# A change to a kernel

A Trainium2 kernel in raw Bass. Each change is traced through the code before it is run; then its result is given, and at the end why.

## The inputs

From the reference program:

~~~python
kernel_name = 'mk_decoder_preln_d1_seqx_r4_ad7e61'
~~~

The reference program's inputs, by name, type and shape:

~~~text
x: float32 [8, 256, 512]
ctx_2048: float32 [8, 256, 512]
L0_attn_Wq: float32 [512, 512]
L0_attn_bq: float32 [512]
L0_attn_Wk: float32 [512, 512]
L0_attn_bk: float32 [512]
L0_attn_Wv: float32 [512, 512]
L0_attn_bv: float32 [512]
L0_attn_Wo: float32 [512, 512]
L0_attn_bo: float32 [512]
L0_xattn_ssm_kernel: float32 [32, 512]
L0_xattn_D: float32 [32]
L0_ffn_Wr: float32 [512, 12]
L0_ffn_br: float32 [12]
L0_ffn_w1: float32 [12, 512, 1280]
L0_ffn_b1: float32 [12, 1280]
L0_ffn_w2: float32 [12, 1280, 512]
L0_ffn_b2: float32 [12, 512]
L0_ffn_Wp1: float32 [512, 256]
L0_ffn_bp1: float32 [256]
L0_ffn_Wp2: float32 [256, 1]
L0_ffn_bp2: float32 [1]
~~~

## The kernel

This version passes the check below. Parts that the changes do not touch are left out, as marked.

~~~python
from contextlib import ExitStack
import concourse.bass as bass
from concourse import mybir
# ... lines 4 to 9 stand in the diff
AX_X = mybir.AxisListType.X
P = 128
B, S, D = 8, 256, 512
KD = D // P
TPB = S // P
NT = B * TPB
HEADS = 16
HD = D // HEADS
START, RECENT = 26, 64
NK = START + RECENT
SCALE = float(HD) ** -0.5
# ... lines 21 to 27 left out
YE = (WRAP + CH) * ND
NKV = 4
QE = 2 * CH
KPAD = 640
E, TOPK = 12, 3
FF = 1280
KF = FF // P
NTILE = NT * TOPK + E
TRASH = NT * P
WS = KD * FF + KF * D
WC = 512
# ... lines 39 to 44 stand in the diff
C_IOTA = C_ONE + P
C_ROPE = C_IOTA + P
C_LOW = C_ROPE + 3 * HD
C_TOK = C_LOW + E * E
C_TRASH = C_TOK + NT
HALVES = 2
BH = B // HALVES
C_GRP = C_TRASH + 1
NCONST = C_GRP + 2 * BH - 1
def view(ap, off, dims):
    return bass.AP(tensor=ap.tensor, offset=ap.offset + off, ap=[ap.ap[0]] + [list(d) for d in dims])
def bc(ap, n):
    return bass.AP(tensor=ap.tensor, offset=ap.offset, ap=[list(d) for d in ap.ap] + [[0, n]])
class Steps:
    def __init__(self, eng, sem, base=0):
        self.eng, self.sem, self.base, self.n = eng, sem, base, 0
    def do(self, ins):
        self.n += 1
        ins.then_inc(self.sem, 1)
        self.eng.wait_ge(self.sem, self.base + self.n)
def attention(nc, xs, cst, x, wqT, wkT, wvT, woT, bq, bk, bv, bo, consts, stats1):
    with ExitStack() as ctx:
        def sb(name, shape, dt=F32):
            return ctx.enter_context(nc.sbuf_tensor(name, shape, dt))
        def psum(name, shape):
            return ctx.enter_context(nc.psum_tensor(name, shape, F32))
        def sem(name):
            return ctx.enter_context(nc.semaphore(name))
# ... lines 73 to 134 left out
        block = ctx.enter_context(nc.Block())
        @block.sync
        def _(sp):
            xt = x.rearrange("b (t p) d -> p (b t) d", p=P)
            for i in range(4):
                sp.dma_start(xs[:, 4 * i:4 * i + 4, :], xt[:, 4 * i:4 * i + 4, :]).then_inc(x_in[i], 16)
            for w, src, s in ((wq, wqT, wq_in), (wk, wkT, wk_in), (wv, wvT, wv_in), (wo, woT, wo_in)):
                sp.dma_start(w[:].rearrange("p (k n) -> p k n", k=KD),
                             src.rearrange("(k p) n -> p k n", p=P)).then_inc(s, 16)
        @block.scalar
        def _(act):
            act.dma_start(cst[:], consts).then_inc(c_in, 16)
# ... lines 147 to 152 left out
            def evac(done, n, dst, src):
                act.wait_ge(done, n)
                nc.scalar.activation(dst, src, ACT.Copy).then_inc(t_evac, 1)
            def evac_x(b, t):
                lo, hi, at = ((0, START, 0), (P - RECENT, P, START))[t]
# ... lines 158 to 160 left out
                nc.scalar.activation(xT[:, t], ps, ACT.Copy).then_inc(t_evac, 1)
# ... lines 162 to 174 left out
            def evac_pt(b, t):
                for f in range(2):
                    act.wait_ge(pt_done, 4 * b + 2 * t + f + 1)
                    nc.scalar.activation(view(pT[:], f * 8 * P, [[4 * P, 2], [1, 4 * P]]),
                                         ps_s[0:NK, 2 * f:2 * f + 2], ACT.Copy).then_inc(pt_evac, 1)
            def evac_o(b, t):
                act.wait_ge(pv_done, 2 * b + t + 1)
                nc.scalar.activation(oT[:], ps_o[:], ACT.Copy).then_inc(o_evac, 1)
# ... lines 183 to 207 left out
        def _(pool):
# ... lines 209 to 240 left out
        def _(dve):
# ... lines 242 to 250 left out
            nc.vector.tensor_scalar(rstd[:], mv[:, :, 1], EPS, None, ALU.add).then_inc(var_ready, 1)
# ... lines 252 to 254 left out
            def normalise(b, t):
# ... lines 256 to 258 left out
                nc.vector.tensor_scalar(xn[:, t], xs[:, i], mv[:, i, 0:1], rstd[:, bass.ds(i, 1)],
                                        ALU.subtract, ALU.mult).then_inc(xn_ready, 1)
            def add_bias(b, j, bank):
# ... lines 262 to 270 left out
                nc.vector.tensor_tensor(dst, ps_p[0:n, bank], bias[0:n], ALU.add).then_inc(p_evac, 1)
            def softmax_top(b, t, steps):
                dve.wait_ge(s_done, 2 * b + t + 1)
                for f in range(2):
                    sc = view(ps_s[:], f * 1024, [[512, 2], [NK, 4], [1, NK]])
                    steps.do(nc.vector.tensor_reduce(view(mx[:], 8 * f, [[4, 2], [1, 4]]), sc, AX_X, ALU.max))
                    nc.vector.tensor_scalar(nmx[:, t, 8 * f:8 * f + 8], mx[:, 8 * f:8 * f + 8], -SCALE, None,
                                            ALU.mult).then_inc(nmx_ready, 1)
            def softmax_sum(b, t, steps):
                for f in range(2):
# ... lines 281 to 284 left out
                    nc.vector.tensor_tensor(probs, probs, bc(rd, NK), ALU.mult).then_inc(p_ready, 1)
# ... lines 286 to 325 left out
        def _(pe):
# ... lines 327 to 380 left out
            def p_v(b, t):
# ... lines 382 to 385 left out
                for k in range(KD):
                    for g in range(4):
                        head, at = 4 * k + g, (4 * g + k) * P
# ... lines 389 to 432 left out
def convolution(nc, xs, cst, stats1, res, ctx_rev, taps, diag, kpad):
    with ExitStack() as ctx:
        def sb(name, shape, dt=F32):
            return ctx.enter_context(nc.sbuf_tensor(name, shape, dt))
        def psum(name, shape):
            return ctx.enter_context(nc.psum_tensor(name, shape, F32))
        def sem(name):
            return ctx.enter_context(nc.semaphore(name))
# ... lines 441 to 468 left out
        block = ctx.enter_context(nc.Block())
        @block.sync
        def _(sp):
# ... lines 472 to 477 left out
            def load_toe(h, par, first):
                at = h * KPAD
                if not first:
                    at, n = sp.snap(at), sp.snap(h + 1)
                    sp.wait_ge(conv_done, n)
                sp.dma_start(toe[:, par], bass.AP(tensor=kpad.tensor, offset=at, ap=[[1, P], [1, D]]))\
                    .then_inc(toe_in[par], 16)
            def load_cc(h, par, first):
# ... lines 486 to 489 left out
                sp.dma_start(cc[:, par], bass.AP(tensor=ctx_rev.tensor, offset=row,
                                                 ap=[[LB * B * CE, P], [1, LB * B * CE]])).then_inc(cc_in[par], 16)
# ... lines 492 to 509 left out
        def _(pool):
            pool.sem_inc(kv_ready, 2)
            nc.gpsimd.memset(kp[:], 0.0).then_inc(pad_zero, 1)
            def multiply(h, buf, free):
                pool.wait_ge(cc_in[buf % 2], h * 8 + (16 - 8 * (buf % 2)))
                if free:
                    pool.wait_ge(prod_ready, h)
                c = cc[:, buf % 2]
                nc.gpsimd.tensor_tensor(
                    view(kv[:, buf], 0, [[ND * CH, LB * B], [ND, CH], [1, ND]]),
                    view(c, 0, [[CE, LB * B], [1, CH], [0, ND]]),
                    view(c, 0, [[CE, LB * B], [1, CH], [1, ND]]), ALU.mult).then_inc(kv_ready, 1)
            for h in range(NKV):
                multiply(h, h, h == NKV - 1)
            with pool.Fori(1, SH // NKV) as i:
                for buf in range(NKV):
                    multiply(NKV * i + buf, buf, True)
        @block.scalar
        def _(act):
            act.sem_inc(even_copied, 1)
            act.sem_inc(ye_ready, 2)
            act.wait_ge(var_ready, 1)
            nc.scalar.activation(rstd[:], rstd[:], ACT.Sqrt).then_inc(std_ready, 1)
            with act.Fori(0, B) as b:
                act.wait_ge(xt_done, 2 * b + 1)
                nc.scalar.activation(q_tile(qe, b, 0, 0), ps_tile(ps, 0), ACT.Copy)
                nc.scalar.activation(q_tile(qe, b, 0, CH), ps_tile(ps, 0), ACT.Copy).then_inc(even_copied, 1)
            def evacuate(h, par):
                act.wait_ge(conv_done, h + 3)
                act.wait_ge(prod_ready, h + 1)
                for at, src, n in ((0, (CH - WRAP) * ND, WRAP * ND), (WRAP * ND, 0, CH * ND)):
                    ins = nc.scalar.activation(
                        view(ye[:, par], at, [[B * YE, LB], [YE, B], [1, n]]),
                        view(ps[:], 4 * par * 512 + src, [[512, LB], [CH * ND, B], [1, n]]), ACT.Copy)
                ins.then_inc(ye_ready, 1)
            with act.Fori(0, SH // 2) as i:
                evacuate(2 * i, 0)
                evacuate(2 * i + 1, 1)
        @block.tensor
        def _(pe):
# ... lines 550 to 558 left out
            def convolve(h, buf):
                par = buf % 2
                pe.wait_ge(toe_in[par], h * 8 + (16 - 8 * par))
# ... lines 562 to 575 left out
        def _(dve):
# ... lines 577 to 579 left out
            nc.vector.tensor_tensor(kp[:, P - 1:P], kp[:, P - 1:P], dd[:], ALU.add).then_inc(pad_ready, 1)
# ... lines 581 to 584 left out
            nc.vector.tensor_scalar(rstd[:], mv[:, :, 1], EPS, None, ALU.add).then_inc(var_ready, 1)
            dve.wait_ge(std_ready, 1)
            steps.do(nc.vector.reciprocal(rstd[:], rstd[:]))
            def normalise(b, t, first):
# ... lines 589 to 591 left out
                nc.vector.tensor_scalar(xn[:, t], xs[:, i], mv[:, i, 0:1], rstd[:, bass.ds(i, 1)],
                                        ALU.subtract, ALU.mult).then_inc(xn_ready, 1)
# ... lines 594 to 606 left out
            def contract(h, par):
# ... lines 608 to 620 left out
                nc.vector.tensor_reduce(view(res[:], h * CH, [[S, LB * B], [1, CH]]),
                                        view(o, 0, [lb_o, [CH, CH], [1, CH]]), AX_X, ALU.add).then_inc(res_ready, 1)
# ... lines 623 to 630 left out
def logits_phase(nc, xs, cst, res, prob, wr, br, b1, b1_sb, x2d, xnd, acc):
    with ExitStack() as ctx:
        def sb(name, shape, dt=F32):
            return ctx.enter_context(nc.sbuf_tensor(name, shape, dt))
        def psum(name, shape):
            return ctx.enter_context(nc.psum_tensor(name, shape, F32))
        def sem(name):
            return ctx.enter_context(nc.semaphore(name))
# ... lines 639 to 646 left out
        ps_r = psum("ps_r", [P, 2, 512])
# ... lines 648 to 662 left out
        block = ctx.enter_context(nc.Block())
        @block.sync
        def _(sp):
            sp.dma_start(wr_sb[:].rearrange("p (k e) -> p k e", k=KD), wr.rearrange("(k p) e -> p k e", p=P))\
                .then_inc(small_in, 16)
            sp.dma_start(br_sb[:], br.partition_broadcast(P)).then_inc(small_in, 16)
            sp.dma_start(b1_sb[:], b1).then_inc(small_in, 16)
            def store(b, t, dram, src, ready, out):
                at = sp.snap((2 * b + t) * (P * D))
                n = sp.snap(2 * b + t + 1)
                sp.wait_ge(ready, n)
                sp.dma_start(bass.AP(tensor=dram.tensor, offset=at, ap=[[D, P], [1, D]]), src)\
                    .then_inc(out, 16)
            x2t = x2d.rearrange("(t p) d -> p t d", p=P)
            for i in range(4):
                sp.wait_ge(x2_ready, 4 * i + 4)
                sp.dma_start(x2t[:, 4 * i:4 * i + 4], xs[:, 4 * i:4 * i + 4]).then_inc(x2_out, 16)
            with sp.Fori(0, B) as b:
                for t in range(TPB):
                    store(b, t, xnd, xn[:, t], xn_ready, xn_out[t])
            sp.wait_ge(x2_out, 16 * 4)
            sp.wait_ge(xn_out[0], 16 * B)
            sp.wait_ge(xn_out[1], 16 * B)
            sp.wait_ge(small_in, 48)
        @block.gpsimd
        def _(pool):
            nc.gpsimd.memset(zeros[:], 0.0).then_inc(zeroed, 1)
            pool.wait_ge(zeroed, 1)
            pool.dma_start(acc.rearrange("(t p) d -> p t d", p=P), view(zeros[:], 0, [[0, NT + 1], [1, D]]))\
                .then_inc(acc_out, 16)
            pool.wait_ge(acc_out, 16)
        @block.scalar
        def _(act):
            act.sem_inc(xt_evac, 2)
            act.wait_ge(var_ready, 1)
            nc.scalar.activation(rstd[:], rstd[:], ACT.Sqrt).then_inc(std_ready, 1)
            def evacuate(b, t):
                act.wait_ge(xt_done, 2 * b + t + 1)
                act.wait_ge(logit_done, 2 * b + t + 1)
                nc.scalar.activation(xT[:, t], ps_x[:, t], ACT.Copy).then_inc(xt_evac, 1)
            with act.Fori(0, B) as b:
                evacuate(b, 0)
                evacuate(b, 1)
        @block.tensor
        def _(pe):
            ident = cst[:, C_ID:C_ID + P]
            pe.sem_inc(logit_done, 2)
            for i in range(NT):
                if i > 1:
                    pe.wait_ge(x2_ready, i - 1)
                for l in range(LB):
                    at = (l * B + i // TPB) * S + i % TPB * P
                    last = nc.tensor.transpose(ps_r[:, i % 2, l * P:(l + 1) * P], res[:, at:at + P], ident)
# ... lines 716 to 735 left out
        @block.vector
        def _(dve):
# ... lines 738 to 741 left out
            def add_conv(b, t):
                i = 2 * b + t
                dve.wait_ge(rt_done, i + 1)
                v.tensor_tensor(xs[:, i], xs[:, i], ps_r[:, t], ALU.add).then_inc(x2_ready, 1)
# ... lines 746 to 754 left out
            v.tensor_scalar(rstd[:], mv[:, :, 1], EPS, None, ALU.add).then_inc(var_ready, 1)
            dve.wait_ge(std_ready, 1)
            do(v.reciprocal(rstd[:], rstd[:]))
            def normalise(b, t, first):
# ... lines 759 to 762 left out
                v.tensor_scalar(xn[:, t], xs[:, i], mv[:, i, 0:1], rstd[:, bass.ds(i, 1)],
                                ALU.subtract, ALU.mult).then_inc(xn_ready, 1)
            def take_logits(b, t):
                dve.wait_ge(logit_done, 2 * b + t + 3)
                v.tensor_tensor(prob[:, 2 * b + t], ps_l[:, t, 0:E], br_sb[:], ALU.add).then_inc(logit_read, 1)
            normalise(0, 0, True)
            normalise(0, 1, True)
            dve.wait_ge(small_in, 48)
            with dve.Fori(0, B - 1) as b:
                normalise(b + 1, 0, False)
                normalise(b + 1, 1, False)
                take_logits(b, 0)
                take_logits(b, 1)
# ... lines 776 to 782 stand in the diff
            return ctx.enter_context(nc.sbuf_tensor(name, shape, dt))
        def psum(name, shape):
            return ctx.enter_context(nc.psum_tensor(name, shape, F32))
        def sem(name):
            return ctx.enter_context(nc.semaphore(name))
        TE = NT * E
        ex = sb("ex", [P, NT, E])
        rank = sb("rank", [P, NT, E])
# ... lines 791 to 805 stand in the diff
        dve_step = sem("dve_step_r")
        exp_in, exp_out = sem("exp_in"), sem("exp_out")
# ... lines 808 to 840 stand in the diff
            flat = sel[:].rearrange("p t e -> p (t e)")
            nc.tensor.matmul(ps_c[:, 0:TE], cst[:, C_UP:C_UP + P], flat, start=True, stop=True)
            nc.tensor.matmul(ps_m[:, 0:TE], cst[:, C_ONE:C_ONE + P], flat, start=True, stop=True)
            nc.tensor.matmul(ps_m[:, TE:2 * TE], cst[:, C_ONE:C_ONE + P], ew[:].rearrange("p t e -> p (t e)"),
# ... lines 845 to 854 stand in the diff
        def _(dve):
# ... lines 856 to 861 stand in the diff
            dve.wait_ge(exp_out, 1)
            do(v.tensor_reduce(den, ex[:], AX_X, ALU.add))
            do(v.reciprocal(den, den))
            do(v.tensor_tensor(prob[:], ex[:], bc(den, E), ALU.mult))
            gt = view(work[:], 0, [[E * E, NT], [E, E], [1, E]])
            eq = view(work[:], NT * E * E, [[E * E, NT], [E, E], [1, E]])
            other = view(prob[:], 0, [[E, NT], [0, E], [1, E]])
            own = view(prob[:], 0, [[E, NT], [1, E], [0, E]])
            low = view(cst[:], C_LOW, [[0, NT], [E, E], [1, E]])
            v.tensor_tensor(gt, other, own, ALU.is_gt)
            do(v.tensor_tensor(eq, other, own, ALU.is_equal))
            do(v.tensor_tensor(eq, eq, low, ALU.mult))
            do(v.tensor_tensor(gt, gt, eq, ALU.add))
            do(v.tensor_reduce(rank[:], gt, AX_X, ALU.add))
            do(v.tensor_scalar(sel[:], rank[:], float(TOPK), None, ALU.is_lt))
            do(v.tensor_reduce(mx, prob[:], AX_X, ALU.max))
            v.tensor_tensor(ex[:], prob[:], bc(mx, E), ALU.subtract).then_inc(exp_in, 1)
            dve.wait_ge(exp_out, 2)
            do(v.tensor_tensor(ex[:], ex[:], sel[:], ALU.mult))
# ... lines 881 to 892 stand in the diff
            do(v.tensor_tensor(weight, weight, inv, ALU.mult))
            full = view(work[:], 0, [[NT, E], [1, NT]])
            do(v.tensor_scalar(inv, count, 1.0 / P, None, ALU.mult))
            do(v.tensor_tensor(full, bc(inv, NT), view(cst[:], C_IOTA, [[0, E], [1, NT]]), ALU.is_gt))
            do(v.tensor_reduce(ntile, full, AX_X, ALU.add))
            pair = view(work[:], 0, [[E, E], [1, E]])
            do(v.tensor_tensor(pair, view(cst[:], C_LOW, [[E, E], [1, E]]), view(ntile, 0, [[0, E], [1, E]]), ALU.mult))
            do(v.tensor_reduce(tstart, pair, AX_X, ALU.add))
            v.tensor_copy(tstart_i[:], tstart[0:1])
            do(v.tensor_tensor(tend, tstart, ntile, ALU.add))
            tile_e = view(work[:], 0, [[E, NTILE], [1, E]])
            expert, is_e, first = tile_f[:, 0], tile_f[:, 1], tile_f[:, 2]
            do(v.tensor_tensor(tile_e, view(cst[:], C_IOTA, [[1, NTILE], [0, E]]), view(tend, 0, [[0, NTILE], [1, E]]),
                               ALU.is_ge))
            do(v.tensor_reduce(expert, tile_e, AX_X, ALU.add))
            do(v.tensor_scalar(expert, expert, float(E - 1), None, ALU.min))
            v.tensor_copy(eid[:], expert[0:1])
# ... lines 910 to 945 stand in the diff
            do(v.tensor_scalar(expert, expert, trash, None, ALU.add))
# ... lines 947 to 955 stand in the diff
    with ExitStack() as ctx:
        def sb(name, shape, dt=F32):
            return ctx.enter_context(nc.sbuf_tensor(name, shape, dt))
        def psum(name, shape):
            return ctx.enter_context(nc.psum_tensor(name, shape, F32))
        def sem(name):
            return ctx.enter_context(nc.semaphore(name))
        gi = sb("gi", [P, 2], U32)
        si = sb("si", [P, 2], U32)
        tick = sb("tick", [P, 5])
# ... lines 966 to 997 left out
        block = ctx.enter_context(nc.Block())
        def first_tile(eng, e, each):
            return eng.snap(eng.value_load(tstart_i[0:1, bass.ds(e, 1)], min_val=0, max_val=NTILE) * each + 1)
        @block.sync
        def _(sp):
            def load(e, slot):
                n = first_tile(sp, e - 1, 1)
                row = sp.snap(e * D) if not isinstance(e, int) else e * D
                for c in range(NCHUNK):
                    at = sp.snap(e * (P * WS) + c * WC)
                    split = sp.snap(e * NCHUNK + c - NSTAGE + 1)
                    sp.wait_ge(split_done, split)
                    sp.dma_start(stage[:, c % NSTAGE], bass.AP(tensor=wcat.tensor, offset=at, ap=[[WS, P], [1, WC]]))\
                        .then_inc(stage_in[c % NSTAGE], 16)
                sp.wait_ge(y_ready, n)
                sp.dma_start(b2_sb[:, slot], bass.AP(tensor=b2.tensor, offset=row, ap=[[0, P], [1, D]]))\
                    .then_inc(b2_in, 16)
            with sp.Fori(0, E // 2 - 1) as i:
                load(2 * i + 1, 1)
                load(2 * i + 2, 0)
            load(E - 1, 1)
            sp.wait_ge(b2_in, 16 * E)
            sp.wait_ge(y_done, first_tile(sp, E - 1, 1))
            x2t = x2d.rearrange("(t p) d -> p t d", p=P)
            for h in range(HALVES):
                part = slice(h * NT // HALVES, (h + 1) * NT // HALVES)
                sp.dma_start(x2[:, part], x2t[:, part]).then_inc(x2_in, 16)
            sp.wait_ge(x2_in, 16 * HALVES)
        @block.vector
        def _(dve):
            def split(e, c):
# ... lines 1029 to 1038 stand in the diff
                for c in range(N1):
                    split(e, c)
                dve.wait_ge(y_done, first_tile(dve, e - 1, 1))
                nc.vector.tensor_tensor(turn[:], wt[:, 0:1], wt[:, 0:1], ALU.add)
                for c in range(N1, NCHUNK):
                    split(e, c)
                dve.wait_ge(b2_in, 16 * e + 16)
                b2_w = view(b2_sb[:], (e % 2) * D, [[1, D]])
                nc.vector.tensor_tensor(b2_w, b2_w, view(wexp[:], e, [[0, D]]), ALU.mult).then_inc(b2_ready, 1)
        @block.gpsimd
        def _(pool):
# ... lines 1050 to 1052 left out
            def settle(k):
                nc.gpsimd.tensor_tensor(tick[:, k:k + 1], wt[:, 0:1], wt[:, 0:1], ALU.add)
            def gather(i, par):
                nc.gpsimd.tensor_copy(gi[:, par:par + 1], gidx[:, bass.ds(i, 1)]).then_inc(gi_ready, 1)
                pool.wait_ge(gi_ready, i + 1)
                settle(0)
                pool.indirect_dma_start(xg[:, par], None, xnd,
                                        bass.IndirectOffsetOnAxis(ap=gi[:, par:par + 1], axis=0))\
                    .then_inc(g_in[par], 16)
            def x_lo(i):
                pool.wait_ge(xh_ready, i + 2)
                nc.gpsimd.tensor_tensor(xl[:], xf[:], xh[:].bitcast(F32), ALU.subtract).then_inc(xl_ready, 1)
            def h_lo(i):
                pool.wait_ge(hh_ready, i + 1)
                nc.gpsimd.tensor_tensor(hl[:], h[:], hh[:].bitcast(F32), ALU.subtract).then_inc(hl_ready, 1)
            def result(i, par, later):
                e = pool.value_load(eid[0:1, bass.ds(i, 1)], min_val=0, max_val=E - 1)
                pool.wait_ge(b2_ready, e + 1)
                settle(1)
                pool.wait_ge(y_evac, i + 2)
                nc.gpsimd.tensor_tensor(y[:, par], y[:, par], view(b2_sb[:], (e % 2) * D, [[1, D]]), ALU.add)\
                    .then_inc(y_ready, 1)
                nc.gpsimd.tensor_copy(si[:, par:par + 1], sidx[:, bass.ds(i, 1)]).then_inc(si_ready, 1)
# ... lines 1076 to 1082 left out
                pool.indirect_dma_start(acc, bass.IndirectOffsetOnAxis(ap=si[:, par:par + 1], axis=0),
                                        y[:, par], None, compute_op=ALU.add).then_inc(added, 16)
            def tile(i, par, gather_next=True, x_next=True, later=True):
                h_lo(i)
                if gather_next:
                    pool.wait_ge(x_done, i + 2)
                    gather(i + 3, 1 - par)
                if x_next:
                    x_lo(i + 2)
                result(i, par, later)
# ... lines 1093 to 1100 left out
            with pool.Fori(1, NTILE // 2 - 2) as j:
                tile(2 * j, 0)
                tile(2 * j + 1, 1)
            for i in range(NTILE - 4, NTILE):
                tile(i, i % 2, i + 3 < NTILE, i + 2 < NTILE)
            pool.wait_ge(added, 16 * NTILE)
        @block.scalar
        def _(act):
# ... lines 1109 to 1111 left out
            def evac_x(i):
                act.wait_ge(x_done, i + 1)
                act.wait_ge(xl_ready, i + 1)
                nc.scalar.activation(xf[:], ps_x[:], ACT.Copy)
                nc.scalar.activation(xh[:], ps_x[:], ACT.Copy).then_inc(xh_ready, 1)
            def evac_h(i):
                act.wait_ge(hl_ready, i + 1)
                for c, (lo, hi) in enumerate(CHUNKS):
                    act.wait_ge(h_done, 3 * i + c + 2)
                    nc.scalar.activation(h[:, lo:hi], ps_h[:, c, 0:hi - lo], ACT.Copy).then_inc(h_evac, 1)
            def hidden(i):
                e = act.value_load(eid[0:1, bass.ds(i, 1)], min_val=0, max_val=E - 1)
                nc.scalar.activation(b1_now[:], b1_sb[:, bass.ds(e * KF, KF)], ACT.Copy).then_inc(b1_ready, 1)
# ... lines 1125 to 1131 left out
                nc.scalar.activation(hh[:], h[:], ACT.Copy).then_inc(hh_ready, 1)
            def evac_y(i, par, later):
# ... lines 1134 to 1136 left out
                nc.scalar.activation(y[:, par], ps_y[:], ACT.Copy, scale=wt[:, bass.ds(i, 1)]).then_inc(y_evac, 1)
# ... lines 1138 to 1155 left out
        def _(pe):
# ... lines 1157 to 1161 left out
            def x_t(i, j, par):
                pe.wait_ge(g_in[par], 16 * j + 16)
# ... lines 1164 to 1169 left out
            def first_product(i, e, first):
                pe.wait_ge(split_done, e * NCHUNK + N1)
# ... lines 1172 to 1193 left out
            def second_product(i, e):
                pe.wait_ge(split_done, e * NCHUNK + NCHUNK)
# ... lines 1196 to 1221 left out
def finish(nc, cst, x2, x2_in, acc, wp1, bp1, wp2, bp2, out):
    PH = wp1.shape[1]
    KP = PH // P
    with ExitStack() as ctx:
        def sb(name, shape, dt=F32):
            return ctx.enter_context(nc.sbuf_tensor(name, shape, dt))
        def psum(name):
            return ctx.enter_context(nc.psum_tensor(name, [P, HALVES, 512], F32))
        def sem(name):
            return ctx.enter_context(nc.semaphore(name))
# ... lines 1232 to 1247 left out
        z_done, z_ready, e_ready, step, gated, stored = (
            sem(n) for n in ("z_done", "z_ready", "e_ready", "step_e", "gated", "stored"))
        block = ctx.enter_context(nc.Block())
        @block.sync
        def _(sp):
            src = acc.rearrange("(t p) d -> p t d", p=P)
            for b in range(B):
                sp.dma_start(o[:, TPB * b:TPB * (b + 1)], src[:, TPB * b:TPB * (b + 1)]).then_inc(o_in[b], 16)
            dst = out.rearrange("b (t p) d -> p (b t) d", p=P)
            for b in range(B):
                sp.wait_ge(gated, TPB * (b + 1))
                sp.dma_start(dst[:, TPB * b:TPB * (b + 1)], o[:, TPB * b:TPB * (b + 1)]).then_inc(stored, 16)
            sp.wait_ge(stored, 16 * B)
        @block.scalar
        def _(act):
            act.dma_start(bp1_sb[:], bp1).then_inc(small_in, 16)
            act.dma_start(wp2_sb[:], wp2).then_inc(small_in, 16)
            act.dma_start(bp2_sb[:], bp2.partition_broadcast(P)).then_inc(small_in, 16)
            act.dma_start(wp1_sb[:], wp1.rearrange("(k p) n -> p k n", p=P)).then_inc(small_in, 16)
            for h in range(HALVES):
                act.wait_ge(pooled_done, h + 1)
                if h:
                    act.wait_ge(pt_done, h)
                nc.scalar.activation(pooled[:], ps_pool[0:BH, h], ACT.Copy, scale=1.0 / S).then_inc(pooled_ready, 1)
                act.wait_ge(pt_done, h + 1)
                nc.scalar.activation(pooled_t[:, h], ps_pt[:, h, 0:KD * BH], ACT.Copy).then_inc(pt_ready, 1)
                act.wait_ge(small_in, 64)
                act.wait_ge(hid_done, h + 1)
                for c in range(KP):
                    last = nc.scalar.activation(hid[:, h, c], ps_hid[:, h, c * BH:(c + 1) * BH], ACT.Relu,
                                                bias=bp1_sb[:, c:c + 1])
                last.then_inc(hid_ready, 1)
                act.wait_ge(z_ready, h + 1)
                zh = z[:, h * BH:(h + 1) * BH]
                nc.scalar.activation(zh, zh, ACT.Exp, scale=-1.0).then_inc(e_ready, 1)
        @block.tensor
        def _(pe):
            ident = cst[0:BH, C_ID:C_ID + BH]
            def pool_half(h):
                for b in range(h * BH, (h + 1) * BH):
                    pe.wait_ge(o_in[b], 16)
                    at = C_GRP + BH - 1 - b % BH
                    for t in range(TPB):
                        last = nc.tensor.matmul(ps_pool[0:BH, h], cst[:, at:at + BH], o[:, TPB * b + t],
# ... lines 1292 to 1314 left out
        @block.vector
        def _(dve):
            do = Steps(dve, step).do
            dve.wait_ge(small_in, 64)
            nc.vector.tensor_copy(wp2_b[:], bc(wp2_sb[:], P)).then_inc(wide, 1)
            dve.wait_ge(x2_in, 16 * HALVES)
            for h in range(HALVES):
                zh = z[:, h * BH:(h + 1) * BH]
                dve.wait_ge(z_done, h + 1)
                nc.vector.tensor_scalar(zh, ps_z[:, h, 0:BH], bp2_sb[:], None, ALU.add).then_inc(z_ready, 1)
                dve.wait_ge(e_ready, h + 1)
                do(nc.vector.tensor_scalar(zh, zh, 1.0, None, ALU.add))
                do(nc.vector.reciprocal(zh, zh))
                do(nc.vector.tensor_scalar(zh, zh, 0.7, -0.8, ALU.is_gt, ALU.mult))
                do(nc.vector.tensor_scalar(zh, zh, 1.0, None, ALU.add))
                for i in range(h * NT // HALVES, (h + 1) * NT // HALVES):
                    if i % TPB == 0:
                        dve.wait_ge(o_in[i // TPB], 16)
                    b = i // TPB
                    nc.vector.scalar_tensor_tensor(o[:, i], o[:, i], z[:, b:b + 1], x2[:, i],
                                                   ALU.mult, ALU.add).then_inc(gated, 1)
def decoder_layer(nc, out, **a):
    with ExitStack() as ctx:
        def sb(stack, name, shape, dt=F32):
            return stack.enter_context(nc.sbuf_tensor(name, shape, dt))
        cst = sb(ctx, "cst", [P, NCONST])
        tabs = (sb(ctx, "gidx", [P, NTILE], U32), sb(ctx, "sidx", [P, NTILE], U32), sb(ctx, "wt", [P, NTILE]),
                sb(ctx, "eid", [1, NTILE], I32), sb(ctx, "tstart_i", [1, E], I32), sb(ctx, "wexp", [P, E]))
# ... lines 1343 to 1347 left out
        with ExitStack() as mid:
            prob = sb(mid, "prob", [P, NT, E])
            with ExitStack() as early:
                xs = sb(early, "xs", [P, NT, D])
                stats1 = sb(early, "stats1", [P, NT, 6])
                attention(nc, xs, cst, a["x"], a["L0_attn_Wq"], a["L0_attn_Wk"], a["L0_attn_Wv"], a["L0_attn_Wo"],
                          a["L0_attn_bq"], a["L0_attn_bk"], a["L0_attn_bv"], a["L0_attn_bo"], a["consts"], stats1)
                res = sb(early, "res", [P, LB * B * S])
                convolution(nc, xs, cst, stats1, res, a["ctx_rev"], a["L0_xattn_ssm_kernel"], a["L0_xattn_D"], kpad)
                logits_phase(nc, xs, cst, res, prob, a["L0_ffn_Wr"], a["L0_ffn_br"], a["L0_ffn_b1"], b1_sb,
                             x2d, xnd, acc)
            with ExitStack() as late:
                w_hi = late.enter_context(nc.sbuf_tensor("w_hi", [P, 2, WS], F32R, side="right"))
                w_lo = late.enter_context(nc.sbuf_tensor("w_lo", [P, 2, WS], F32R, side="right"))
                x2_in = late.enter_context(nc.semaphore("x2_in"))
                x2 = w_hi[:, 0, 0:NT * D].bitcast(F32).rearrange("p (t d) -> p t d", d=D)
                with ExitStack() as busy:
                    def right(name, shape, dt=F32):
                        return busy.enter_context(nc.sbuf_tensor(name, shape, dt, side="right"))
                    stage = right("stage", [P, NSTAGE, WC])
                    b2_sb = right("b2_sb", [P, 2, D])
                    stage_in = [busy.enter_context(nc.semaphore(f"stage_in{i}")) for i in range(NSTAGE)]
# ... lines 1370 to 1376 stand in the diff
                finish(nc, cst, x2, x2_in, acc, a["L0_ffn_Wp1"], a["L0_ffn_bp1"], a["L0_ffn_Wp2"], a["L0_ffn_bp2"], out)
def const_table():
    import numpy as np
    c = np.zeros((P, NCONST), np.float32)
    p = np.arange(P)
    c[:, C_ID:C_ID + P] = p[:, None] == p[None]
    c[:, C_UP:C_UP + P] = p[:, None] < p[None]
    c[:, C_ONE:C_ONE + P] = 1
    c[:, C_IOTA:C_IOTA + P] = p[None]
    theta = (np.float32(1.0) / np.float32(10000.0) ** (np.arange(0, HD, 2, dtype=np.float32) / np.float32(HD)))
    key_pos = np.where(p < START, p, S - NK + p)
# ... lines 1388 to 1393 left out
    c[:, C_TOK:C_TOK + NT] = 1 + p[:, None] + P * np.arange(NT)[None]
# ... lines 1395 to 1397 left out
def kernel(**inputs):
# ... lines 1399 to 1412 left out
    arrays["wcat"] = _np.concatenate([w1, w2], axis=-1)
# ... lines 1414 to 1423 left out
~~~

## The check

Each version is built for the chip and then run in the instruction-level simulator with its race detector on. The run must end, and the outputs must be finite and agree with the reference within bounds. A version can fail by a data race, a semaphore race, a deadlock, NaN or inf, wrong values, a read of memory that it has not written, or a refusal by the build. The simulator fills memory that was never written with NaN and refuses most reads of bytes that still belong to an earlier tile.

## Change 1, to the kernel above

~~~diff
--- before.py
+++ after.py
@@ -4,6 +4,7 @@
 F32 = mybir.dt.float32
 F32R = mybir.dt.float32r
 I32 = mybir.dt.int32
+BF16 = mybir.dt.bfloat16
 U32 = mybir.dt.uint32
 ACT = mybir.ActivationFunctionType
 ALU = mybir.AluOpType
@@ -39,6 +40,9 @@
 NCHUNK = WS // WC
 N1 = KD * FF // WC
 NSTAGE = 4
+NPART = 4
+WQ = WS // NPART
+PER = NCHUNK // NPART
 C_ID = 0
 C_UP = C_ID + P
 C_ONE = C_UP + P
@@ -776,7 +780,7 @@
             take_logits(B - 1, 0)
             take_logits(B - 1, 1)
             dve.wait_ge(logit_read, NT + 2)
-def route(nc, cst, prob, w_hi, w_lo, stage, stage_in, split_done, wcat, b2, b2_sb, b2_in, b2_ready, tabs):
+def route(nc, cst, prob, w_hi, w_lo, split_done, wcat, b2, b2_sb, b2_in, b2_ready, tabs):
     gidx, sidx, wt, eid, tstart_i, wexp = tabs
     with ExitStack() as ctx:
         def sb(name, shape, dt=F32):
@@ -791,15 +795,18 @@
         sel = sb("sel", [P, NT, E])
         ew = sb("ew", [P, NT, E])
         slot = sb("slot", [P, NT, E])
-        before = sb("before", [P, NT, E])
+        before = sb("before", [P, 2, NT + 1, E])
         col = sb("col", [P, 2, NT])
         cnt = sb("cnt", [P, 6, E])
         slot3 = sb("slot3", [P, TOPK, NT])
         slot3_i = sb("slot3_i", [P, 3, TOPK * NT], I32)
-        slot3_f = sb("slot3_f", [P, 2, TOPK * NT])
+        slot3_h = sb("slot3_h", [P, 2, TOPK * NT], BF16)
+        iota_h = sb("iota_h", [P, P], BF16)
         tile_f = sb("tile_f", [P, 3, NTILE])
-        ONE_HOT = NT * (P + NTILE)
-        work = sb("work", [P, 2 * ONE_HOT])
+        PLACE, TILE = NT * P, NT * NTILE
+        work = sb("work", [P, 2 * NT * E * E])
+        hot = work[:].bitcast(BF16)
+        at_tile = 2 * PLACE + 4 * TILE
         ps_c = psum("ps_c", [P, 512])
         ps_m = psum("ps_m", [P, 512])
         ps_r = psum("ps_r2", [P, 1, 512])
@@ -808,33 +815,36 @@
         sel_ready, counted = sem("sel_ready"), sem("counted")
         hot_ready, hot_used = sem("hot_ready"), sem("hot_used")
         cast = sem("cast")
+        w_in = [sem(f"w_in{q}") for q in range(NPART)]
+        def place_hot(k):
+            return hot[:, (k % 2) * PLACE:(k % 2 + 1) * PLACE]
+        def value_hot(k):
+            at = 2 * PLACE + (k % 2) * 2 * TILE
+            return hot[:, at:at + 2 * TILE]
         block = ctx.enter_context(nc.Block())
         @block.sync
         def _(sp):
             sp.dma_start(b2_sb[:, 0], bass.AP(tensor=b2.tensor, offset=0, ap=[[0, P], [1, D]])).then_inc(b2_in, 16)
-            for c in range(NCHUNK):
-                if c >= NSTAGE:
-                    sp.wait_ge(split_done, c - NSTAGE + 1)
-                sp.dma_start(stage[:, c % NSTAGE], wcat[0, :, c * WC:(c + 1) * WC]).then_inc(stage_in[c % NSTAGE], 16)
+            for q in range(NPART):
+                sp.dma_start(w_lo[:, 0, q * WQ:(q + 1) * WQ].bitcast(F32), wcat[0, :, q * WQ:(q + 1) * WQ])\
+                    .then_inc(w_in[q], 16)
             sp.wait_ge(b2_in, 16)
-            for buf in range(NSTAGE):
-                sp.wait_ge(stage_in[buf], 16 * (NCHUNK // NSTAGE))
-        @block.gpsimd
-        def _(pool):
-            for c in range(NCHUNK):
-                pool.wait_ge(cast, c + 1)
-                nc.gpsimd.tensor_tensor(w_lo[:, 0, c * WC:(c + 1) * WC], stage[:, c % NSTAGE],
-                                        w_hi[:, 0, c * WC:(c + 1) * WC].bitcast(F32), ALU.subtract)\
-                    .then_inc(split_done, 1)
+            for q in range(NPART):
+                sp.wait_ge(w_in[q], 16)
         @block.scalar
         def _(act):
-            for n in range(2):
+            def exp(n):
                 act.wait_ge(exp_in, n + 1)
                 nc.scalar.activation(ex[:], ex[:], ACT.Exp).then_inc(exp_out, 1)
-            for c in range(NCHUNK):
-                act.wait_ge(stage_in[c % NSTAGE], 16 * (c // NSTAGE) + 16)
-                nc.scalar.activation(w_hi[:, 0, c * WC:(c + 1) * WC], stage[:, c % NSTAGE], ACT.Copy)\
-                    .then_inc(cast, 1)
+            def upper(q):
+                act.wait_ge(w_in[q], 16)
+                nc.scalar.activation(w_hi[:, 0, q * WQ:(q + 1) * WQ], w_lo[:, 0, q * WQ:(q + 1) * WQ].bitcast(F32),
+                                     ACT.Copy).then_inc(cast, 1)
+            exp(0)
+            upper(0)
+            exp(1)
+            for q in range(1, NPART):
+                upper(q)
         @block.tensor
         def _(pe):
             pe.wait_ge(sel_ready, 1)
@@ -845,10 +855,10 @@
                              start=True, stop=True).then_inc(counted, 1)
             for k in range(TOPK):
                 pe.wait_ge(hot_ready, k + 1)
-                oc, oa = one_hots(work, k, ONE_HOT)
+                oc, oa = place_hot(k), value_hot(k)
                 for t in range(NT):
-                    last = nc.tensor.matmul(ps_r[:, 0, 0:NTILE], oc[:, t * P:(t + 1) * P],
-                                            oa[:, t * NTILE:(t + 1) * NTILE], start=(k == 0 and t == 0),
+                    last = nc.tensor.matmul(ps_r[:, 0, 0:2 * NTILE], oc[:, t * P:(t + 1) * P],
+                                            oa[:, t * 2 * NTILE:(t + 1) * 2 * NTILE], start=(k == 0 and t == 0),
                                             stop=(k == TOPK - 1 and t == NT - 1))
                 last.then_inc(hot_used, 1)
         @block.vector
@@ -856,6 +866,11 @@
             v = nc.vector
             steps = Steps(dve, dve_step)
             do = steps.do
+            def lower(q):
+                dve.wait_ge(cast, q + 1)
+                raw = w_lo[:, 0, q * WQ:(q + 1) * WQ]
+                v.tensor_tensor(raw, raw.bitcast(F32), w_hi[:, 0, q * WQ:(q + 1) * WQ].bitcast(F32), ALU.subtract)\
+                    .then_inc(split_done, PER)
             mx, den = col[:, 0], col[:, 1]
             do(v.tensor_reduce(mx, prob[:], AX_X, ALU.max))
             v.tensor_tensor(ex[:], prob[:], bc(mx, E), ALU.subtract).then_inc(exp_in, 1)
@@ -881,12 +896,20 @@
             do(v.tensor_reduce(den, ex[:], AX_X, ALU.add))
             do(v.reciprocal(den, den))
             v.tensor_tensor(ew[:], ex[:], bc(den, E), ALU.mult).then_inc(sel_ready, 1)
+            v.memset(before[:, :, 0], 0.0)
+            v.tensor_copy(iota_h[:], cst[:, C_IOTA:C_IOTA + P])
+            lower(0)
             dve.wait_ge(counted, 1)
             count, inv, weight, ntile, tstart, tend = (wexp[:] if i == 2 else cnt[:, i] for i in range(6))
-            do(v.memset(before[:, 0], 0.0))
-            for t in range(1, NT):
-                do(v.tensor_tensor(before[:, t], before[:, t - 1], ps_m[:, (t - 1) * E:t * E], ALU.add))
-            do(v.tensor_tensor(count, before[:, NT - 1], ps_m[:, (NT - 1) * E:NT * E], ALU.add))
+            do(v.tensor_copy(before[:, 0, 1:], ps_m[:, 0:TE].rearrange("p (t e) -> p t e", e=E)))
+            step, par = 1, 0
+            while step <= NT:
+                v.tensor_copy(before[:, 1 - par, 1:step + 1], before[:, par, 1:step + 1])
+                do(v.tensor_tensor(before[:, 1 - par, step:], before[:, par, step:], before[:, par, 0:NT + 1 - step],
+                                   ALU.add))
+                step, par = 2 * step, 1 - par
+            upto = before[:, par]
+            do(v.tensor_copy(count, upto[:, NT]))
             v.tensor_reduce(weight, view(ps_m[:], TE, [[1, E], [E, NT]]), AX_X, ALU.add)
             do(v.tensor_scalar(inv, count, 1.0, None, ALU.max))
             do(v.reciprocal(inv, inv))
@@ -910,36 +933,40 @@
             do(v.tensor_tensor(tile_e, view(cst[:], C_IOTA, [[0, NTILE], [1, E]]), bc(expert, E), ALU.is_equal))
             do(v.tensor_tensor(tile_e, tile_e, view(weight, 0, [[0, NTILE], [1, E]]), ALU.mult))
             do(v.tensor_reduce(wt[:], tile_e, AX_X, ALU.add))
-            do(v.tensor_tensor(slot[:], before[:], ps_c[:, 0:TE].rearrange("p (t e) -> p t e", e=E), ALU.add))
+            do(v.tensor_tensor(slot[:], upto[:, 0:NT], ps_c[:, 0:TE].rearrange("p (t e) -> p t e", e=E), ALU.add))
             do(v.tensor_scalar(inv, tstart, float(P), None, ALU.mult))
             do(v.tensor_tensor(slot[:], slot[:], view(inv, 0, [[0, NT], [1, E]]), ALU.add))
             for k in range(TOPK):
                 do(v.scalar_tensor_tensor(ex[:], rank[:], float(k), slot[:], ALU.is_equal, ALU.mult))
                 do(v.tensor_reduce(slot3[:, k], ex[:], AX_X, ALU.add))
             s_all, s_tile, s_place = (slot3_i[:, i] for i in range(3))
-            f_tile, f_place = slot3_f[:, 0], slot3_f[:, 1]
+            h_tile, h_place = slot3_h[:, 0], slot3_h[:, 1]
             do(v.tensor_copy(s_all, slot3[:].rearrange("p k t -> p (k t)")))
             v.tensor_single_scalar(s_tile, s_all, 7, ALU.arith_shift_right)
             do(v.tensor_single_scalar(s_place, s_all, P - 1, ALU.bitwise_and))
-            v.tensor_copy(f_tile, s_tile)
-            do(v.tensor_copy(f_place, s_place))
+            v.tensor_copy(h_tile, s_tile)
+            do(v.tensor_copy(h_place, s_place))
+            in_tile = hot[:, at_tile:at_tile + TILE].rearrange("p (t c) -> p t c", t=NT)
             for k in range(TOPK):
                 if k > 1:
                     dve.wait_ge(hot_used, k - 1)
-                oc, oa = one_hots(work, k, ONE_HOT)
-                oc = oc.rearrange("p (t c) -> p t c", t=NT)
-                oa = oa.rearrange("p (t c) -> p t c", t=NT)
-                v.tensor_tensor(oc, view(cst[:], C_IOTA, [[0, NT], [1, P]]),
-                                bc(f_place[:, k * NT:(k + 1) * NT], P), ALU.is_equal)
-                do(v.tensor_tensor(oa, view(cst[:], C_IOTA, [[0, NT], [1, NTILE]]),
-                                   bc(f_tile[:, k * NT:(k + 1) * NT], NTILE), ALU.is_equal))
-                v.tensor_tensor(oa, oa, bc(cst[:, C_TOK:C_TOK + NT], NTILE), ALU.mult).then_inc(hot_ready, 1)
+                oc = place_hot(k).rearrange("p (t c) -> p t c", t=NT)
+                oa = value_hot(k).rearrange("p (t h c) -> p t h c", t=NT, h=2)
+                do(v.tensor_tensor(in_tile, view(iota_h[:], 0, [[0, NT], [1, NTILE]]),
+                                   bc(h_tile[:, k * NT:(k + 1) * NT], NTILE), ALU.is_equal))
+                v.tensor_tensor(oc, view(iota_h[:], 0, [[0, NT], [1, P]]),
+                                bc(h_place[:, k * NT:(k + 1) * NT], P), ALU.is_equal)
+                v.tensor_scalar(oa[:, :, 0], in_tile, cst[:, C_TOK:C_TOK + 1], None, ALU.mult)
+                v.tensor_tensor(oa[:, :, 1], in_tile, bc(iota_h[:, 0:NT], NTILE), ALU.mult).then_inc(hot_ready, 1)
+            lower(1)
             dve.wait_ge(hot_used, TOPK)
-            m = ps_r[:, 0, 0:NTILE]
+            m_place, m_tile = ps_r[:, 0, 0:NTILE], ps_r[:, 0, NTILE:2 * NTILE]
             used, tok = is_e, first
             trash = cst[:, C_TRASH:C_TRASH + 1]
-            v.tensor_scalar(used, m, 0.5, None, ALU.is_gt)
-            do(v.tensor_scalar(tok, m, -1.0, 0.0, ALU.add, ALU.max))
+            v.tensor_scalar(used, m_place, 0.5, None, ALU.is_gt)
+            do(v.tensor_scalar(tok, m_tile, float(P), -1.0, ALU.mult, ALU.add))
+            do(v.tensor_tensor(tok, tok, m_place, ALU.add))
+            do(v.tensor_scalar(tok, tok, 0.0, None, ALU.max))
             v.tensor_copy(gidx[:], tok)
             do(v.tensor_scalar(expert, tok, trash, None, ALU.subtract))
             do(v.tensor_tensor(expert, expert, used, ALU.mult))
@@ -947,9 +974,6 @@
             v.tensor_copy(sidx[:], expert)
             dve.wait_ge(b2_in, 16)
             v.tensor_scalar(b2_sb[:, 0], b2_sb[:, 0], wexp[:, 0:1], None, ALU.mult).then_inc(b2_ready, 1)
-def one_hots(work, k, size):
-    at = (k % 2) * size
-    return work[:, at:at + NT * P], work[:, at + NT * P:at + size]
 def experts(nc, cst, w_hi, w_lo, stage, stage_in, split_done, wcat, b2, b2_sb, b2_in, b2_ready, b1_sb, xnd, x2d, x2,
             x2_in, acc, tabs):
     gidx, sidx, wt, eid, tstart_i, wexp = tabs
@@ -1029,10 +1053,14 @@
                 n = e * NCHUNK + c
                 at = (e % 2) * WS + c * WC
                 hi, lo = (view(w[:], at, [[1, WC]]) for w in (w_hi, w_lo))
-                dve.wait_ge(stage_in[c % NSTAGE], e * (16 * NCHUNK // NSTAGE) + 16 * (c // NSTAGE) + 16)
+                dve.wait_ge(stage_in[c % NSTAGE], (e - 1) * (16 * NCHUNK // NSTAGE) + 16 * (c // NSTAGE) + 16)
                 nc.vector.tensor_copy(hi, stage[:, c % NSTAGE]).then_inc(w_rounded, 1)
                 dve.wait_ge(w_rounded, n - NCHUNK + 1)
                 nc.vector.tensor_tensor(lo, stage[:, c % NSTAGE], hi.bitcast(F32), ALU.subtract).then_inc(split_done, 1)
+            for q in range(NPART // 2, NPART):
+                raw = w_lo[:, 0, q * WQ:(q + 1) * WQ]
+                nc.vector.tensor_tensor(raw, raw.bitcast(F32), w_hi[:, 0, q * WQ:(q + 1) * WQ].bitcast(F32),
+                                        ALU.subtract).then_inc(split_done, PER)
             with dve.Fori(1, E) as e:
                 dve.wait_ge(h_done, first_tile(dve, e - 1, 3))
                 nc.vector.tensor_tensor(turn[:], wt[:, 0:1], wt[:, 0:1], ALU.add)
@@ -1370,7 +1398,7 @@
                     split_done = busy.enter_context(nc.semaphore("split_done"))
                     b2_in = busy.enter_context(nc.semaphore("b2_in"))
                     b2_ready = busy.enter_context(nc.semaphore("b2_ready"))
-                    route(nc, cst, prob, w_hi, w_lo, stage, stage_in, split_done, a["wcat"], a["L0_ffn_b2"], b2_sb,
+                    route(nc, cst, prob, w_hi, w_lo, split_done, a["wcat"], a["L0_ffn_b2"], b2_sb,
                           b2_in, b2_ready, tabs)
                     experts(nc, cst, w_hi, w_lo, stage, stage_in, split_done, a["wcat"], a["L0_ffn_b2"], b2_sb, b2_in,
                             b2_ready, b1_sb, xnd, x2d, x2, x2_in, acc, tabs)
~~~

### Trace

1. Hunks in order.
- `BF16` is added, with `NPART`, `WQ`, `PER`.
- `route` loses `stage, stage_in`.
- `before` becomes [P,2,17,12]; `slot3_h` and `iota_h` are bf16; `work` shrinks and gets a bf16 alias `hot`.
- New `w_in[q]`, `place_hot`, `value_hot`. Sync loads expert 0's raw weights into `w_lo`. The gpsimd block goes, and Scalar's `upper` writes `w_hi`.
- PE multiplies bf16 one-hots into `ps_r`, 120 columns wide.
- DVE gets `lower`, a doubling scan, new one-hots and a new `tok` decode.
- `one_hots` is removed.
- `experts`: the `stage_in` count is rebased and the last two quarters are subtracted there. The call site matches.

2. Constants. `WS` = 4*1280 + 10*512 = 10240, `NCHUNK` = 20, `N1` = 10, `WQ` = 2560, `PER` = 5, `NT` = 16, `NTILE` = 60, `TE` = 192. Quarters 0 and 1 cover columns 0..5119, which is the W1 part; quarters 2 and 3 cover W2.

3. Does `hot` fit in `work`? `work` has 2*16*144 = 4608 fp32, or 9216 bf16. Place buffers use 2*2048 = 4096. Value buffers use 4*960 = 3840, ending at 7936 = `at_tile`. `in_tile` ends at 8896. It fits. The fp32 uses `gt` and `eq` fill exactly 2304 each; `tile_e` needs 720. The last fp32 reader, `do(v.tensor_reduce(wt[:], tile_e, ...))`, is waited for before the one-hots. Net SBUF use falls.

4. Are the bf16 values exact? `iota_h` holds 0..127, `h_place` up to 127, `h_tile` up to 59, and `C_TOK` column 0 is 1+p, up to 128. All fit in eight significant bits. The products have one factor of 0 or 1, so they are exact, and PSUM sums in fp32. A used slot gets `m_place` = 1+p and `m_tile` = t, so `tok` = 128t - 1 + 1 + p, the token index. An unused slot gives -1, then 0 by the max, with `used` = 0. This equals the old result.

5. Operands of the new instructions. bf16 stationary [128,128] and moving [128,120] go to fp32 PSUM, 480 bytes in one bank. `v.tensor_scalar(oa[:, :, 0], in_tile, cst[:, C_TOK:C_TOK + 1], ...)` has an fp32 [P,1] scalar, which the Trainium skill lets differ from the stream's dtype (VectorE: scalar operands). In the decode, `tok` plus `m_place` has a single PSUM input. No bf16 reduction is present, so there is no low-precision accumulation on DVE. Removing gpsimd from a block is harmless in form: `finish` has none either.

6. One-hot ordering. For k=0, `in_tile` is written under `do`; then `oc`, `oa[..0]` and `oa[..1]` follow, the last incrementing `hot_ready`. Is `oc` complete at that increment? The Trainium skill says a following DVE op, if held, does not start until the pipe has emptied, though this does not make a same-engine RAW safe; here the reader is PE, behind the last op's completion. For k=1, the `in_tile` write follows an unwaited read of it by the preceding op: a write after a read in one strict FIFO, where the read stream precedes the later op. For k=2, `dve.wait_ge(hot_used, 1)` protects place and value buffer 0 from PE. `in_tile` is never read by PE. No fault.

7. Scan. Is row 0 written? `v.memset(before[:, :, 0], 0.0)` writes it in both halves, and the waited `do(v.tensor_copy(before[:, 0, 1:], ...))` follows it. Step 1: copy row 1, add rows 1..16 with 0..15. Step 8: the copy covers 1..8, the add 8..16. Step 16: the copy covers 1..16, the add row 16 with row 0. Row `step` is written by both the copy and the add: a WAW on one in-order engine, and the added term is row 0 = 0, so both values agree. Reads of the next trip come after the add's `do`, which is behind the copy. After five trips `par` = 1, and row t is the sum of the first t tiles. `upto[:, NT]` is the count and `upto[:, 0:NT]` the exclusive prefix. The values are integers, so order does not change them.

8. Weights in `route`. DMA to `w_lo` as F32 increments `w_in[q]` by 16, one semaphore per quarter. `upper(q)` waits for 16, reads `w_lo`, writes `w_hi`, increments `cast`. `lower(q)` waits `cast` >= q+1, then writes `w_lo` in place, element onto element, after Act's read. The DMA is ordered to DVE through Act. `lower` writes through the F32R view, so PE's operand is a rounded write. No fault for q = 0, 1.

9. Deadlock? Act's order is exp(0), upper(0), exp(1), upper(1..3). DVE waits `exp_out` 2 before `lower(0)`; upper(0) needs only a DMA. PE's counting matmuls need `sel_ready`, issued before `lower(0)`. `lower(1)` stands after the third `hot_ready`. No cycle.

10. `split_done`. `route` gives 5+5 = 10; the two subtractions in `experts` make 20. PE's first product of expert 0 waits 10, its second 20. Sync's load for e=1 waits 17, 18, 19, 20 for c=0..3, all met at 20, then 21 at c=4 after the first `split`. All increments come from DVE in order. The skill's overview lists compute increments as 1; is 5 legal on an engine instruction? The printed `pool.sem_inc(kv_ready, 2)` shows immediates above 1, though not on a compute op. That remains a small risk.

11. `stage_in`. `route` no longer adds 80 per buffer, so e=1, c=0 should wait 16: (1-1)*80 + 0 + 16. c=19: 16*4 + 16 = 80. e=2 starts at 96. Correct. `w_rounded` with n-20+1 starts at 1, unchanged.

12. Quarters 2 and 3 in `experts`. DVE reads `w_hi` quarters written by Act in `route`; `cast` 3 and 4 are never waited for. Does anything order them? Only the end of `route`'s `nc.Block()`. Sync's final `w_in` waits cover the DMAs but not Act. If the block end lets engines run on without draining, this is a race. The all-engine barrier is described as drain plus wait across five engines, and the language text does not spell out the block's own exit. The closing `dve.wait_ge(logit_read, NT + 2)` of `logits_phase` shows caution at a block end. On the other hand, the `ExitStack` frees `cast` and SBUF there for reuse, which needs Act to be quiet. The drained barrier is the likelier reading.

13. PE concurrency in `experts`. The first product reads `w_hi`/`w_lo` columns 0..5119, while DVE writes 5120..10239 of `w_lo`. The second product waits for 20. Disjoint.

14. Start of `route`: the DMA into `w_lo` may cover memory of the earlier phases. Their DMAs are waited for inside their own blocks, and the DVE tail by the `logit_read` wait. Act's and PE's last work feeds those logits.

15. Weighing. Values, counts and space agree. The riskiest access is the read of `w_hi` quarters 2 and 3 by DVE in `experts`, closed only by the end of `block = ctx.enter_context(nc.Block())` in `route`; if that does not drain, a data race comes first. Second is the increment of 5. The forecast is a pass.

Verdict before the run: it passes the check (chance of passing: 77 in 100).

### Result

The version failed with a data race.

~~~text
RaceCondition: Single-core race (core 0)
WRITE(before) without proper synchronization with prior op WRITE(before) which is DVE instruction #509, but this WRITE is only synchronized with DVE instructions through #508.
Prior Instruction I-2147 : DVE TensorCopy wait:S[dve_step_r]>=14 out=[dt.float32@before_set+216:[[408, 128], [1, 12]]] in=[dt.float32@before_set+12:[[408, 128], [1, 12]]] 
Current Instruction I-2148 : DVE TensorTensor out=[dt.float32@before_set+216:[[408, 128], [1, 192]]] in=[dt.float32@before_set+12:[[408, 128], [1, 192]], dt.float32@before_set:[[408, 128], [1, 192]]] op=AluOpType.add  update:S[dve_step_r]++1
~~~

## Trying a fix

Step 7 found it: I-2147 (DVE #509) and I-2148 are the first trip's copy and add, both writing `before_set+216`, half 1's row 1. Equal values and an in-order engine do not order the writes; the copy needs a completion wait, which `do` supplies for every trip.

~~~diff
--- before.py
+++ after.py
@@ -905,5 +905,5 @@
             step, par = 1, 0
             while step <= NT:
-                v.tensor_copy(before[:, 1 - par, 1:step + 1], before[:, par, 1:step + 1])
+                do(v.tensor_copy(before[:, 1 - par, 1:step + 1], before[:, par, 1:step + 1]))
                 do(v.tensor_tensor(before[:, 1 - par, step:], before[:, par, step:], before[:, par, 0:NT + 1 - step],
                                    ALU.add))
~~~

Each copy now increments `dve_step_r` and is waited for before the add overwrites row `step`, in all five trips. `Steps` counts for itself, and no printed line waits for a literal value of that semaphore, so no count shifts. No space is added. What remains is a fault hidden behind this one: the unwaited rewrite of `in_tile`, the increment of 5, or Act's last writes of `w_hi` at the block's end. A pass is likelier. Chance of passing: 77 in 100.

The patched version failed with a data race.

~~~text
RaceCondition: Single-core race (core 0)
WRITE(work) without proper synchronization with prior op READ(work) which is DVE instruction #555, but this WRITE is only synchronized with DVE instructions through #552.
Prior Instruction I-2232 : DVE TensorTensor out=[dt.bfloat16@work_set+4156:[[9216, 128], [120, 16], [1, 60]]] in=[dt.bfloat16@work_set+7936:[[9216, 128], [1, 960]], dt.bfloat16@iota_h_set:[[128, 128], [1, 16], [0, 60]]] op=AluOpType.mult  update:S[hot_ready]++1
Current Instruction I-2233 : DVE TensorTensor out=[dt.bfloat16@work_set+7936:[[9216, 128], [1, 960]]] in=[dt.bfloat16@iota_h_set:[[128, 128], [0, 16], [1, 60]], dt.bfloat16@slot3_h_set+16:[[96, 128], [1, 16], [0, 60]]] op=AluOpType.is_equal  update:S[dve_step_r]++1
~~~

### A second try, on top of the first

The scan race is gone; it hid a second one, which step 6 passed as a write after a read in one FIFO. `work_set+7936` is `at_tile`, so the buffer is `in_tile`. I-2232, DVE #555, is the trip's last product: it reads `in_tile`, writes `oa[:, :, 1]` and increments `hot_ready`. I-2233 is the next trip's `is_equal`, which rewrites `in_tile`. Counting back, #554 and #553 are the other product and `oc`, and #552 is the last write under `do`, which is what the message grants. Going from k=1 to k=2, `hot_used` 1 proves only trip 0. A repair can let DVE wait for its previous trip's products; `hot_ready` >= k supplies that with no new semaphore.

~~~diff
--- before.py
+++ after.py
@@ -951,4 +951,6 @@
                 if k > 1:
                     dve.wait_ge(hot_used, k - 1)
+                if k:
+                    dve.wait_ge(hot_ready, k)
                 oc = place_hot(k).rearrange("p (t c) -> p t c", t=NT)
                 oa = value_hot(k).rearrange("p (t h c) -> p t h c", t=NT, h=2)
~~~

Trips 1 and 2 wait for `hot_ready` 1 and 2, each raised by DVE's own earlier product, so neither wait can deadlock, and both products' reads are over before `in_tile` is rewritten. No increment is added and PE's counts stand. The unwaited `sidx` write already reaches `experts` in the passing kernel, likely through the block's end, which favours the `w_hi` read there. The increment of 5 and anything further hidden remain. Chance of passing: 80 in 100.

The patched version passed the check.

The run confirms that both reported races are gone and that no further fault stops the simulator's check; the patched version was not run on a chip. The first run tested the `do` alone; the wait on `hot_ready` never ran alone. Both cure by ordering. The scan had another cure: ending the copy at row `step`-1, and leaving it out of the first trip, where it would be empty, would also part the writes.

The last forecast leans on `sidx`, wrongly: Pool reads it after `pool.wait_ge(b2_ready, e + 1)`, which a later DVE instruction raises, so it says nothing about the block's end.

## Why change 1 failed

The rule comes from the messages: between two DVE writes of the same bytes, and between a DVE read and a later DVE write of the bytes it read, the check wants a completion wait or an explicit drain. Issue order on DVE is not enough.

Before the change, every write of `before` stood under `do`. There was no shared `in_tile`: each trip built its one-hots in place, in one of two buffers, and `dve.wait_ge(hot_used, k - 1)` guarded the buffer's return at k=2. PE had itself waited on `hot_ready`, so that wait also covered DVE's writes of the first trip. One scratch for all trips needs a wait in every trip after the first.

On a chip, harm is unclear. VectorE is a strict FIFO, and the skill says the next op, if held, waits for the pipe to empty, but calls that no data-visibility fence and measures only stale reads, not write order. Both writes also carry equal values, since row 0 is zero, so a swap would leave the same bytes; a wrong value is unlikely.

The trace in hindsight. Step 7 went wrong. It found the pair, "Row `step` is written by both the copy and the add: a WAW on one in-order engine", and closed it on issue order and equal values. The checker accepts neither. The code showed the gap: the copy stands outside `do`, and `Steps.do` increments and waits.

Step 6 closed a second gap alike, on "one strict FIFO", and the first patched run stopped there. `hot_ready` was awaited only by PE in that loop; the patched version makes DVE wait on it too. Step 6 also rested the completion of `oc` on pipe emptying, which is no data-visibility fence. Its conclusion, that PE may read `oc` once the last product has raised `hot_ready`, stands in the check.

The doubts of steps 10 and 12, the increment of 5 and the `w_hi` reads after the block, are untouched by the patches and passed in the simulator.

To carry over. Compare the byte ranges of each VectorE instruction with those of every earlier one that no wait has yet covered, within a trip and from one trip to the next. Where a write meets an earlier write or read, or a read meets an earlier write, look for a wait between them that shows, directly or through another engine, the completion of the earlier instruction or of a later one on that engine, or for an explicit drain, even if the values agree. Otherwise add one, or part the ranges.
